# A change to a kernel

A Trainium2 kernel in Tile. Each change is traced through the code before it is run; then its result is given, and at the end why.

## The inputs

The reference program's inputs, by name, type and shape:

~~~text
x: float32 [16, 112, 256]
ctx_1024: float32 [16, 375, 256]
mask_BxS2_bf1: bool [16, 375]
mask_1x1xSxS2_ik1: int32 [1, 1, 112, 375]
g_xattn: float32 [4]
g_ffn: float32 [4]
L0_xattn_wq: float32 [256, 256]
L0_xattn_bq: float32 [256]
L0_xattn_wk: float32 [256, 256]
L0_xattn_bk: float32 [256]
L0_xattn_wv: float32 [256, 256]
L0_xattn_bv: float32 [256]
L0_xattn_ln_g: float32 [256]
L0_xattn_ln_b: float32 [256]
L0_xattn_kan_base_w: float32 [256, 256]
L0_xattn_kan_spline_w: float32 [256, 256, 8]
L0_xattn_kan_spline_scaler: float32 [256, 256]
L0_ffn_Wq: float32 [256, 256]
L0_ffn_routers: float32 [255, 256]
L0_ffn_leaf_keys: float32 [256, 256]
L0_ffn_leaf_values: float32 [256, 256]
L0_ffn_Wout_w: float32 [256, 256]
L0_ffn_Wout_b: float32 [256]
L1_xattn_Wq: float32 [1024, 256]
L1_xattn_Wkv: float32 [2048, 256]
L1_xattn_Wout: float32 [256, 1024]
L1_xattn_b_out: float32 [256]
L1_ffn_w1: float32 [8, 256, 128]
L1_ffn_b1: float32 [8, 128]
L1_ffn_w2: float32 [8, 128, 256]
L1_ffn_b2: float32 [8, 256]
L1_ffn_centroids: float32 [8, 256]
L1_ffn_w_route: float32 [8, 256]
L2_xattn_Wq: float32 [256, 256]
L2_xattn_bq: float32 [256]
L2_xattn_Wk: float32 [256, 256]
L2_xattn_bk: float32 [256]
L2_xattn_Wv: float32 [256, 256]
L2_xattn_bv: float32 [256]
L2_xattn_Wo: float32 [256, 256]
L2_xattn_bo: float32 [256]
L2_ffn_ln_w: float32 [256]
L2_ffn_Wg: float32 [256, 8]
L2_ffn_bg: float32 [8]
L2_ffn_W1a: float32 [8, 256, 1024]
L2_ffn_b1a: float32 [8, 1024]
L2_ffn_W1b: float32 [8, 256, 1024]
L2_ffn_b1b: float32 [8, 1024]
L2_ffn_W2: float32 [8, 1024, 256]
L2_ffn_b2: float32 [8, 256]
L3_xattn_Wq: float32 [256, 256]
L3_xattn_bq: float32 [256]
L3_xattn_Wk: float32 [256, 256]
L3_xattn_bk: float32 [256]
L3_xattn_Wv: float32 [256, 256]
L3_xattn_bv: float32 [256]
L3_xattn_Wo: float32 [256, 256]
L3_xattn_bo: float32 [256]
L3_ffn_w1: float32 [8, 704, 256]
L3_ffn_w2: float32 [8, 256, 704]
L3_ffn_w3: float32 [8, 704, 256]
L3_ffn_new_w1: float32 [1, 704, 256]
L3_ffn_new_w2: float32 [1, 256, 704]
L3_ffn_new_w3: float32 [1, 704, 256]
L3_ffn_gate_weight: float32 [8, 256]
L3_ffn_new_gate_weight: float32 [1, 256]
L3_ffn_gate_bias: float32 [1]
~~~

## The kernel

This version passes the check below. Parts that the changes do not touch are left out, as marked.

~~~python
from contextlib import ExitStack
import numpy as np
import concourse.bacc as bacc
import concourse.bass as bass
import concourse.tile as tile
from concourse import mybir
from concourse._compat import with_exitstack
from concourse.bass_utils import run_bass_kernel_spmd
from concourse.masks import make_identity, make_upper_triangular
F32 = mybir.dt.float32
U8 = mybir.dt.uint8
BF16 = mybir.dt.bfloat16
# ... lines 13 to 16 left out
PSUM = bass.MemoryType.PSUM
P = 128
NB, S, KV, D = 16, 112, 375, 256
KC = 125
T = NB * S
NT = T // P
HT = NT // 2
GT = 4 * S
# ... lines 25 to 36 left out
_COLS = {}
def _col_layout():
    at = 0
# ... lines 40 to 47 left out
NCOL = _col_layout()
_ROWS = {}
def _row_layout():
    at = 0
# ... lines 52 to 58 left out
NROW = _row_layout()
C_M8, C_M9, C_KT, C_COS, C_SIN = 0, 64, 145, 520, 632
C_CEN = 744
NCON = 752
@with_exitstack
def flamingo_kernel(ctx, tc, a, out):
    nc = tc.nc
    const = ctx.enter_context(tc.tile_pool(name="const", bufs=1))
# ... lines 67 to 69 left out
    filler, fill_pairs = [], False
    psum = None
    def banks(tag):
        return tc.tile_pool(name=f"{tag}ps", bufs=2, space=PSUM)
# ... lines 74 to 88 left out
        return psum.tile([P, 512], F32, tag="mm", name=name, bufs=1)
# ... lines 90 to 93 left out
    rows = const.tile([P, NROW], F32, name="rows")
    nc.scalar.dma_start(rows, a["rows"].partition_broadcast(P))
    cols = const.tile([P, NCOL], F32, name="cols")
# ... lines 97 to 109 left out
        at, n = _COLS[name]
        return cols[:, at + i:at + i + 1]
    def cmat(name, k, n):
        at, _ = _COLS[name]
        return cols[:, at + k * n:at + (k + 1) * n]
    def row(name, parts=P):
        at, n = _ROWS[name]
# ... lines 117 to 126 left out
    lnp = ctx.enter_context(tc.tile_pool(name="lnp", bufs=3))
# ... lines 128 to 137 left out
    def free(inst):
# ... lines 139 to 184 left out
    def norm_rows(n, bank, tr=None, act=True, scale_by=None, keep=None, h=None):
# ... lines 186 to 188 left out
        tp = bank(f"tp{n}")
        if len(tp.shape) == 2:
            tp = tp[:, :D].rearrange("p (c t) -> p c t", c=2)
        for c in range(2):
            (tr or nc.tensor.transpose)(tp[:, c, :], h[:, c * P:(c + 1) * P], ident)
        if scale_by is not None:
            for c in range(2):
                nc.scalar.activation(
                    hT[:, c, n * P:(n + 1) * P], tp[:, c, :], AF.Identity,
                    scale=col(scale_by, c),
# ... lines 199 to 206 left out
    def mm2(dst, lhs, rhs, mm=None):
        for k in range(2):
            (mm or nc.tensor.matmul)(dst, lhs(k), rhs(k), start=(k == 0), stop=(k == 1))
    def spin(dst, n, src=None, mm=None):
        for _ in range(n):
            (mm or nc.tensor.matmul)(
                dst, ident, rows[:, :dst.shape[1]] if src is None else src, start=True, stop=True
            )
    def gated_add(pool, n, ps, g, bias):
        src = ps
        if bias is not None:
            t = pool.tile([P, D], F32, tag="oadd", name=f"oadd{n}", bufs=2)
            nc.vector.tensor_tensor(t, ps, bias, ALU.add)
            src = t
        nc.vector.scalar_tensor_tensor(x[:, n, :], src, g, x[:, n, :], ALU.mult, ALU.add)
    first_cb = const.tile([P, 2, KV], F32, name="first_cb")
    def context(pool, tag, b, bufs=2):
        if b == 0 and tag in ("a0", "a1"):
            if tag == "a0":
                nc.sync.dma_start(first_cb, cv[:, :, :KV])
            return first_cb
        cb = pool.tile([P, 2, KV], F32, tag="cb", name=f"{tag}cb{b}", bufs=bufs)
        nc.sync.dma_start(cb, cv[:, :, b * KV:(b + 1) * KV])
        return cb
# ... lines 231 to 291 left out
    def attention8(pool, pp, tag, hd, nu, qb, wq, wk, wv, q_out, k_out, unit_done,
                   mask_of=None, beside=(), divide=True, on_act=False, by_act=(0, 1), first=None, extra=None, calm=None):
# ... lines 294 to 296 left out
        units = NB * nu
        made = {}
        def bank(name):
            return pp.tile([P, 512], F32, tag="fm", name=f"{tag}{name}", bufs=3)
        pin = tc.keep_in_program_order
        def mm(*args, **kw):
            pin(nc.tensor.matmul(*args, **kw))
        def tr(*args):
# ... lines 305 to 307 left out
        def both(dst, lhs, rhs):
            for k in range(2):
                mm(dst, lhs(k), rhs(k), start=(k == 0), stop=(k == 1))
        def kv_tasks(w):
            b, un = divmod(w, nu)
            def k_part(c, act):
                if c == 0:
                    if un == 0:
                        made["cb", b] = context(pool, tag, b)
                    made["kT", w] = pool.tile(
                        [P, nc_, KV], F32, tag="kT", name=f"{tag}kT{w}", bufs=2
                    )
                ps = bank(f"kps{w}_{c}")
                both(ps[:, :KV], lambda k: wk(k, un * nc_ + c), lambda k: made["cb", b][:, k, :])
                pin(k_out(made["kT", w][:, c, :], ps[:, :KV], c, act))
            def v_part(i, act):
                if i == 0:
                    made["v", w] = pool.tile([KC, 3, W], F32, tag="v", name=f"{tag}v{w}", bufs=3)
                ps = bank(f"vps{w}_{i}")
                both(ps[:KC, :W], lambda k: made["cb", b][:, k, i * KC:(i + 1) * KC],
                     lambda k: wv(k, un))
# ... lines 329 to 331 left out
        def q_tasks(G):
            n = qb * S
            def q_part(c, act):
                if c == 0:
                    made["qT", G] = pool.tile(
                        [P, nu * nc_, n], F32, tag="qT", name=f"{tag}qT{G}", bufs=2
                    )
                ps = bank(f"qps{G}_{c}")
                both(ps[:, :n], lambda k: wq(k, c), lambda k: hT[:, k, G * n:(G + 1) * n])
                pin(q_out(made["qT", G][:, c, :], ps[:, :n], c, G, act))
# ... lines 342 to 345 left out
        def scores(w, half):
            b, un = divmod(w, nu)
            if mask_of is not None and un == 0 and half == 0:
                made["nm"] = mask_of(b)
# ... lines 350 to 352 left out
            pe = pool.tile([S, 4, KV], F32, tag="pe", name=f"{tag}pe{w}_{half}", bufs=2)
            made["pe", w, half] = pe
            for p in range(2):
                sc = pp.tile([P, 2, 512], F32, tag="sc", name=f"{tag}sc{w}_{half}{p}", bufs=2)
                made["sc", p] = sc
                for j in range(2):
                    c, p0 = where(4 * half + 2 * p + j)
                    mm(sc[:S, j, :KV], made["qT", b // qb][p0:p0 + hd, un * nc_ + c, qs],
                       made["kT", w][p0:p0 + hd, c, :], start=True, stop=True)
            for p in range(2):
                sc = made["sc", p]
                mx = pool.tile([S, 2], F32, tag="mx", name=f"{tag}mx{w}_{half}{p}", bufs=3)
                made["mx", p] = mx
                if mask_of is None:
                    pin(nc.vector.tensor_reduce(mx, sc[:S, :, :KV], AX.X, ALU.max, negate=True))
                else:
                    for j in range(2):
                        pin(nc.vector.tensor_tensor_reduce(
                            pe[:, 2 * p + j, :], sc[:S, j, :KV], made["nm"], 1.0, FMAX, ALU.add,
                            ALU.min, mx[:, j:j + 1],
                        ))
        def exponentials(w, half, p):
            pe, sc, mx = made["pe", w, half], made["sc", p], made["mx", p]
            sums = made["sums", w][:, 4 * half + 2 * p:4 * half + 2 * p + 2]
            for j in range(2):
                e = pe[:, 2 * p + j, :]
                pin(nc.scalar.activation(
                    e, sc[:S, j, :KV] if mask_of is None else e, AF.Exp, bias=mx[:, j:j + 1],
# ... lines 381 to 389 left out
        def by_keys(w, half, p):
            pe = made["pe", w, half]
            if p == 0:
                made["pT", w, half] = pool.tile(
                    [KC, 4, 3 * S], F32, tag="pT", name=f"{tag}pT{w}_{half}", bufs=2
                )
            pT = made["pT", w, half]
            for h in (2 * p, 2 * p + 1):
                tp = bank(f"tp{w}_{half}{h}")
                for i in range(3):
                    tr(tp[:KC, i * S:(i + 1) * S], pe[:, h, i * KC:(i + 1) * KC], ident[:S, :S])
                copy(pT[:, h, :], tp[:KC, :3 * S], h in by_act)
        def values(w, half):
            if half == 0:
                made["po", w] = pp.tile([P, 512], F32, tag="po", name=f"{tag}po{w}", bufs=1)
            po, pT, v = made["po", w], made["pT", w, half], made["v", w]
            side = min(hc, 4)
            for h0 in range(0, 4, side):
                for i in range(3):
                    for h in range(h0, h0 + side):
                        hu = 4 * half + h
                        c, p0 = where(hu)
                        mm(po[p0:p0 + hd, c * S:(c + 1) * S], v[:, i, hu * hd:(hu + 1) * hd],
                           pT[:, h, i * S:(i + 1) * S], start=i == 0, stop=i == 2)
            if half == 1:
                b, un = divmod(w, nu)
                return unit_done(b, un, po, made["sums", w], bank, mm, tr)
# ... lines 417 to 419 left out
        for t in (first(bank, tr) if first else []) + q_tasks(0):
            t(False)
        beside = list(beside)
        late, asked = [], []
        steps = [(w, half) for w in range(units) for half in range(2)]
        group = nu * qb
        for s in range(len(steps) + 1):
            if s < len(steps):
                w, half = steps[s]
                if half == 0:
                    if w % group == 0 and w + group < units:
                        asked = q_tasks(w // group + 1)
                    n = -(-nu * nc_ // group)
                    if extra:
                        late += extra(w, bank, tr)
                    late += asked[:n]
                    asked = asked[n:]
                    if w + 1 < units:
# ... lines 438 to 458 left out
            for t in beside[:2]:
                t()
            beside = beside[2:]
            if calm:
                calm.pop(0)()
# ... lines 464 to 467 left out
    def to_slots(dst, src, second=nc.sync):
        for h in range(8):
            p0 = 32 * (h % 4)
            pin = free if second is nc.sync else pinned
            pin((second if h % 2 else nc.sync).dma_start(dst[p0:p0 + 16, h // 4::2, :], src[16 * h:16 * h + 16, :, :]))
    half_on = [(r // 16) * 16 + (r + 8) % 16 for r in range(32)]
    def rotary_parts(pool, tag, dst, src, cos, sin, sign, pin=free):
        rot = []
        def shuffle():
            rot.append(pool.tile(list(src.shape), F32, tag="rot", name=f"rot{tag}", bufs=1))
            pin(nc.vector.stream_shuffle(rot[0], src, half_on))
        return [
            shuffle,
            lambda: pin(nc.vector.scalar_tensor_tensor(
                rot[0], rot[0], sign, sin, ALU.mult, ALU.mult)),
            lambda: pin(nc.vector.scalar_tensor_tensor(dst, src, sign, cos, ALU.mult, ALU.mult)),
            lambda: pin(nc.vector.tensor_tensor(dst, dst, rot[0], ALU.add)),
        ]
    def kv_store(tag):
        k = dram.tile([NB, P, 2, KV], F32, name=f"{tag}ks")
        v = dram.tile([NB, KC, 3, 512], F32, name=f"{tag}vs")
        return k, v
# ... lines 490 to 517 stand in the diff
                    held["kp"] = ps_pair(f"{tag}kps{b}")
                ps = held["kp"][:, c, :]
            else:
                ps = ps_pt(f"{tag}kps{b}_{c}")
            kc = held["kc"]
# ... lines 523 to 529 stand in the diff
                    held["vp"] = ps_pair(f"{tag}vps{b}")
                ps = held["vp"][:, i0 // 2, :]
            else:
                ps = (ps_o if n == 2 else ps_mm)(f"{tag}vps{b}_{i0}")
            for i in range(n):
                mm2(ps[:KC, i * D:(i + 1) * D],
                    lambda k: held["cb"][:, k, (i0 + i) * KC:(i0 + i + 1) * KC], wv)
            vt = vts[b % 2]
            nc.scalar.copy(
                vt[:, i0:i0 + n, :, :16],
# ... lines 540 to 546 stand in the diff
                     lambda b=b: v_part(b, 0, 2), lambda b=b: v_part(b, 2, 1)]
        return todo
    empty = const.tile([P, D], F32, name="empty")
    nc.vector.memset(empty, 0.0)
    def query_slots(pool, tag):
        return pool.tile([P, 4, T], F32, name=f"{tag}qT", bufs=1)
    def zero_slots(qT, G):
        pinned(nc.vector.memset(qT[:, :, G * GT:(G + 1) * GT], 0.0))
    def k_tiles(pool, tag):
        return [pool.tile([P, 4, KV], F32, name=f"{tag}kT{i}", bufs=1) for i in range(3)]
    def v_tiles(pool, tag):
        return [pool.tile([KC, 3, 512], F32, name=f"{tag}v{i}", bufs=1) for i in range(3)]
    def load_k(kTs, store, b):
        to_slots(kTs[b % 3], store[0][b])
    def load_v(vs_, store, b):
        pinned(nc.sync.dma_start(vs_[b % 3], store[1][b]))
    def first_keys(kTs, store):
        for t in kTs:
            pinned(nc.vector.memset(t, 1.0))
        for b in range(2):
            load_k(kTs, store, b)
    def query_group(pool, tag, qT, wq, q_out, G, ps=None, mm=None, later=None):
        qc = pool.tile([P, 2, GT], F32, tag="qc", name=f"{tag}qc{G}", bufs=2)
        if ps is None:
            ps = ps_pair(f"{tag}qps{G}")
        for c in range(2):
            mm2(ps[:, c, :GT], lambda k: wq(k, c), lambda k: hT[:, k, G * GT:(G + 1) * GT], mm)
        todo = list(q_out(qc, ps, G) or ())
        todo.append(lambda: to_slots(
            qT[:, :, G * GT:(G + 1) * GT], qc, nc.sync if mm else nc.scalar))
# ... lines 577 to 581 left out
    def moments_at(*at):
        return lambda *_: moments(*at, pinned)
    def roots_at(*at):
        return lambda *_: roots(*at, pinned)
    hs = {}
    def scaled_at(n):
        return lambda *_: hs.update({n + i: scaled(n + i, pinned) for i in range(2)})
    def rows_at(n, m=2, scale_by=None):
        def task(room, three, mm, tr):
            ps = room()
            for i in range(m):
                norm_rows(n + i, lambda _: ps[:, 2 * i:2 * i + 2, :], tr, scale_by=scale_by,
                          h=hs.pop(n + i))
        return task
    both = const.tile([P, NT, 16], F32, name="both")
    class Outcome:
        def __init__(self, wo, g, rms, scale_by, w, E, bias, store, with_x):
            self.wo, self.g, self.rms, self.scale_by = wo, g, rms, scale_by
            self.w, self.E, self.bias, self.store, self.with_x = w, E, bias, store, with_x
        def add(self, n, ps, mm=None, pin=free):
            for i in range(2):
                for c in range(2):
                    mm2(ps[:, 2 * i + c, :], lambda k: hT[:, k, (n + i) * P:(n + i + 1) * P],
                        lambda k: self.wo[:, k, c * P:(c + 1) * P], mm)
            xs = x[:, n:n + 2, :].rearrange("p i (c d) -> p (i c) d", c=2)
            pin(nc.vector.scalar_tensor_tensor(xs, ps, self.g, xs, ALU.mult, ALU.add))
        def scale(self, i, pin=free):
            hs[i] = scaled(i, pin)
            nc.sync.dma_start(self.store[0][i * P:(i + 1) * P, :], hs[i])
            if self.with_x:
                nc.sync.dma_start(self.store[1][i * P:(i + 1) * P, :], x[:, i, :])
        def route(self, n, ps, mm=None, pin=free):
            E = self.E
            for i in range(2):
                for k in range(2):
                    (mm or nc.tensor.matmul)(
                        ps[:, 16 * i:16 * i + E], hT[:, k, (n + i) * P:(n + i + 1) * P],
                        self.w(k), start=k == 0, stop=k == 1,
                    )
            pin(nc.vector.tensor_tensor(
# ... lines 622 to 643 stand in the diff
            self.parts[i]()
        def rest(self, tag, bias):
            n = NT - 2
            ps = ps_pair(f"{tag}ops").rearrange("p i (j d) -> p (i j) d", d=P)[:, 2:6, :]
            self.add(n, ps)
            bias[n // 2]()
            moments(n, 2)
            roots(n, 2, rms=self.rms)
            for i in range(n, n + 2):
# ... lines 653 to 661 stand in the diff
            for t in ts:
                nc.vector.memset(t, fill)
            return ts
        mxs = fixed([S, 4, 32], "mx", 3, 0.0)
        mi = pp.tile([P, 512], F32, name=f"{tag}mi", bufs=1)
        M_MX, M_PO, M_OD, M_OT, M_END = 0, S, 2 * S, 2 * S + P, 3 * S + P
        tiles = {}
        def mm(*args, **kw):
            tc.keep_in_program_order(nc.tensor.matmul(*args, **kw))
        def tr(*args):
            tc.keep_in_program_order(nc.tensor.transpose(*args))
        def cols_of(b):
            return slice(b * S, (b + 1) * S)
        def scores(u):
            b, gr = divmod(u, 4)
            kT, mx = kTs[b % 3], mxs[u % 3]
            sc = tiles["sc"] = pp.tile([P, 4, 512], F32, tag="sS", name=f"{tag}sc{u}", bufs=1)
            for j in range(4):
                p0 = 32 * j
                mm(sc[:S, j, :KV], qT[p0:p0 + 32, gr, cols_of(b)], kT[p0:p0 + 32, gr, :],
                   start=True, stop=True)
            for j in range(spins[0] if u < 6 else 0):
                spin(sc[:, j % 4, KV + 1:KV + 1 + P], 1, None, mm)
            if nm is None:
                pinned(nc.vector.tensor_reduce(mx[:, :, 16], sc[:S, :, :KV], AX.X, ALU.min))
            else:
                for j in range(4):
                    ms = pool.tile([S, KV], F32, tag="ms", name=f"{tag}ms{u}_{j}", bufs=2)
                    pinned(nc.vector.tensor_tensor_reduce(
                        ms, sc[:S, j, :KV], nm, 1.0, FMAX, ALU.add, ALU.min, mx[:, j, 16:17]
                    ))
        def maxima(u):
            b, gr = divmod(u, 4)
            tr(mi[:, M_MX:M_MX + S], mxs[u % 3].rearrange("p h r -> p (h r)"), ident[:S, :S])
            qa = pool.tile([P, S], F32, tag="qa", name=f"{tag}qa{u}", bufs=3)
            nc.vector.tensor_tensor(
                qa, mi[:, M_MX:M_MX + S], qT[:, gr, cols_of(b)], ALU.subtract
            )
            tiles["qa", u] = qa
        def by_keys(r):
            heads = range(3 * r, min(3 * r + 3, 4 * units))
            n = len(heads)
            st = pp.tile([P, 3, 512], F32, tag="sT", name=f"{tag}st{r}", bufs=1)
            if maskT is not None:
                for i in range(n):
                    mm(st[:KC, i, :3 * S], ident_b[:KC, :KC], maskT, start=True, stop=False)
            for c in range(3):
                for i, h in enumerate(heads):
                    kT, qa, p0 = kTs[h // 16 % 3], tiles["qa", h // 4], 32 * (h % 4)
                    mm(st[:KC, i, c * S:(c + 1) * S],
                       kT[p0:p0 + 32, h // 4 % 4, c * KC:(c + 1) * KC], qa[p0:p0 + 32, :],
                       start=maskT is None, stop=maskT is None or c == 2)
            pT = pool.tile([KC, 3, 3 * S], F32, tag="pT", name=f"{tag}pT{r}", bufs=4)
            nc.scalar.activation(pT[:, :n, :], st[:KC, :n, :3 * S], AF.Exp)
            tiles["pT", r] = pT
        def values(u):
            v = vs_[u // 4 % 3]
            for c in range(3):
                for h in range(4 * u, 4 * u + 4):
                    p0, hb = 32 * (h % 4), h % 16
                    mm(mi[p0:p0 + 32, M_PO:M_PO + S], v[:, c, 32 * hb:32 * hb + 32],
                       tiles["pT", h // 3][:, h % 3, c * S:(c + 1) * S],
# ... lines 724 to 726 left out
            tiles["od", u] = od
        def by_queries(u):
            tr(mi[:S, M_OD:M_OD + P], tiles["od", u], ident)
        def normalise(u):
# ... lines 731 to 733 left out
            if u % 2 == 0:
                tiles["o", u // 2] = pool.tile([S, P], F32, tag="o", name=f"{tag}o{u}", bufs=2)
            o = tiles["o", u // 2][:, u % 2 * 64:u % 2 * 64 + 64]
# ... lines 737 to 739 left out
            )
        def by_rows(w):
            b, c = divmod(w, 2)
            tr(mi[:, M_OT:M_OT + S], tiles["o", w], ident[:S, :S])
            nc.scalar.copy(oT[:, c, cols_of(b)], mi[:, M_OT:M_OT + S])
        rounds = {}
        for r in range(-(-4 * units // 3)):
            k, i = divmod(r, 4)
            rounds[3 * k + (2, 3, 4, 4)[i], (1, 1, 0, 1)[i]] = r
        if spins[1]:
            sc = pp.tile([P, 4, 512], F32, tag="sS", name=f"{tag}spin", bufs=1)
            spin(sc[:, 0, :], spins[1], None, mm)
        for s in range(units + 6):
# ... lines 753 to 776 stand in the diff
                t()
            if s % 4 == 2 and b + 2 < NB:
                load_k(kTs, store, b + 2)
            if s % 4 == 3 and b + 2 < NB:
                if b == 0:
                    pinned(nc.vector.memset(vs_[2][:, 0, :1], 0.0))
                load_v(vs_, store, b + 2)
    def outcome_bias(pool, tag, wo, bv_at, bias, g):
        bvc = pool.tile([P, 2], F32, name=f"{tag}bvc", bufs=1)
        nc.sync.dma_start(bvc, a["rows"][bv_at:bv_at + D].rearrange("(c p) -> p c", p=P))
        ps = ps_mm(f"{tag}bias")
        mm2(ps[:, :D], lambda k: bvc[:, k:k + 1].to_broadcast([P, P]), lambda k: wo[:, k, :])
        brow = pool.tile([P, D], F32, name=f"{tag}brow", bufs=1)
        nc.vector.tensor_tensor(brow, ps[:, :D], row(bias), ALU.add)
# ... lines 791 to 819 left out
    def row_store(tag):
        rs = dram.tile([T + P, D], F32, name=f"{tag}rows")
# ... lines 822 to 825 left out
    def dispatch(pool, keep, tag, one, two, gates, n_e):
# ... lines 827 to 847 left out
        if not filler:
# ... lines 849 to 916 left out
        if filler:
            fill(len(filler))
# ... lines 919 to 937 left out
    def expert_blocks(
        pool, keep, tag, n_e, weights, chunks, biased, ei, tok, gs, dst, scale_by=None, hooks=None,
    ):
        rs, acc = dst
        nf = len(chunks)
        def block(b):
            e = nc.values_load(
                ei[0:1, b:b + 1], engines=[mybir.EngineType.SP], min_val=0, max_val=n_e - 1,
                skip_runtime_bounds_check_because="clamped to n_e - 1; a count is not negative",
            )
            wa, wb, w2, bias = weights(e, b)
# ... lines 949 to 963 left out
            for c in range(2):
                src = tp[:, c * BK:(c + 1) * BK]
                if scale_by is None:
                    nc.vector.tensor_copy(xT[:, c, :], src)
                else:
                    nc.vector.tensor_scalar(xT[:, c, :], src, col(scale_by, c), None, ALU.mult)
            hid = pool.tile([P, nf, BK], F32, tag="hid", name=f"{tag}hid{b}", bufs=2)
            for f2 in range(0, nf, 2):
                ab = ps_pair(f"{tag}ab{b}_{f2}")
# ... lines 973 to 977 left out
                for f in range(f2, min(f2 + 2, nf)):
                    fn = chunks[f][1]
                    pa, pb = (ab[:fn, f - f2, j * BK:(j + 1) * BK] for j in range(2))
                    s = pool.tile([P, BK], F32, tag="gs", name=f"{tag}gs{b}_{f}", bufs=3)
                    if biased:
                        nc.scalar.activation(s[:fn], pa, AF.Silu, bias=bias(0, f))
                        nc.vector.scalar_tensor_tensor(
                            hid[:fn, f, :], pb, bias(1, f), s[:fn], ALU.add, ALU.mult
# ... lines 986 to 991 left out
            for i in range(2):
                for f, (f0, fn) in enumerate(chunks):
# ... lines 994 to 1001 left out
            for t in (hooks or {}).get(b, ()):
# ... lines 1003 to 1025 left out
    with tc.tile_pool(name="yT", bufs=1) as yTp:
        yT = yTp.tile([P, 2, T], F32, name="yT")
        wq, wk, wv, wbase = (w3(w_l0, i * 512, D) for i in range(4))
        with tc.tile_pool(name="l0x", bufs=2) as pool:
            bqv = pool.tile([P, 2], F32, name="bqv", bufs=1)
            at = _ROWS["bv0"][0]
            nc.scalar.dma_start(bqv, a["rows"][at:at + D].rearrange("(c p) -> p c", p=P))
            nc.vector.tensor_tensor(
                bqv, bqv, cols[:, _COLS["bq0"][0]:_COLS["bq0"][0] + 2], ALU.add
# ... lines 1035 to 1037 left out
            y = pool.tile([S, NB, D], F32, name="y", bufs=1)
            ready, calm, made0 = [], [], []
            ymv = pool.tile([S, NB, 2], F32, name="ymv", bufs=1)
            yrs = pool.tile([S, NB], F32, name="yrs", bufs=1)
            def q_out0(dst, ps, c, G, act):
                if c == 0:
                    res[G] = pool.tile([P, 2, GT], F32, tag="res", name=f"res{G}", bufs=2)
                tc.keep_in_program_order(
                    nc.scalar.activation(res[G][:, c, :], ps, AF.Identity, bias=bqv[:, c:c + 1])
# ... lines 1047 to 1050 left out
            def k_out0(dst, ps, c, act):
                if act:
                    return nc.scalar.activation(dst, ps, AF.Identity, bias=col("bk0", c))
                return nc.vector.tensor_scalar(dst, ps, col("bk0", c), None, ALU.add)
            def unit_done0(b, un, po, sums, bank, mm, tr):
                made0[:] = bank, tr
# ... lines 1057 to 1059 left out
                def by_queries(act):
                    ps = bank(f"yps{b}")
                    for i, src in enumerate((yo, res[b // 4][:, :, qs])):
                        for c in range(2):
                            at = i * D + c * P
                            tr(ps[:S, at:at + P], src[:, c, :], ident)
# ... lines 1066 to 1073 left out
                    calm.append(lambda: stats_of_y(b))
                    for f, last in ends.items():
                        if last == b:
                            at = slice(f, b + 1)
                            calm.append(lambda: inv_sqrt(
# ... lines 1079 to 1095 left out
            def turned_y(b):
                bank, tr = made0
# ... lines 1098 to 1107 left out
            behind = [(4, 5, 6), (7, 8), (9, 10), (11, 12), (13,)]
# ... lines 1109 to 1111 left out
            with tc.tile_pool(name="a0ps", bufs=1, space=PSUM) as pp:
                attention8(
# ... lines 1114 to 1116 left out
                    first=lambda bank, tr: norm0(-1, bank, tr), extra=norm0, calm=calm,
# ... lines 1118 to 1130 left out
        kv_at = kv_stage.enter_context(tc.tile_pool(name="kv2", bufs=2, side="right"))
# ... lines 1132 to 1144 left out
        with tc.tile_pool(name="kan", bufs=2) as pool:
            two_col = pool.tile([P, 1], F32, name="two_col", bufs=1)
            nc.vector.memset(two_col, 2.0)
            for t0 in range(0, T, 256):
# ... lines 1149 to 1160 left out
                for j in range(8):
                    u = pool.tile([P, 512], F32, tag="u", name=f"u{t0}_{j}", bufs=3)
                    nc.scalar.activation(
                        u.rearrange("p (c t) -> p c t", c=2), yb, AF.Abs,
                        bias=con[:, C_CEN + j:C_CEN + j + 1], scale=2.5,
                    )
                    ab = pool.tile([P, 2, 512], F32, tag="ab", name=f"ab{t0}_{j}", bufs=3)
                    nc.vector.tensor_scalar(ab[:, 1, :], u, -1.0, 0.0, ALU.add, ALU.min)
                    nc.scalar.activation(ab[:, 0, :], u, AF.Relu, bias=two_col, scale=-1.0)
                    sq = pool.tile([P, 2, 512], F32, tag="sq", name=f"sq{t0}_{j}", bufs=2)
                    nc.scalar.activation(sq, ab, AF.Square)
                    nc.vector.tensor_tensor(ab, ab, sq, ALU.mult)
                    sp = pool.tile([P, 2, 256], F32, tag="sp", name=f"sp{t0}_{j}", bufs=3)
                    nc.vector.scalar_tensor_tensor(
                        sp.rearrange("p c t -> p (c t)"), ab[:, 1, :], 4.0, ab[:, 0, :],
                        ALU.mult, ALU.add,
                    )
                    add_terms(sp, lambda c: w_sp[c][:, j * D:(j + 1) * D], False, j == 7)
# ... lines 1179 to 1193 left out
    nc.sync.dma_start(first_cb, cv[:, :, :KV])
    w_l1x = [load_w(n) for n in ("w_l1q", "w_l1k", "w_l1v", "w_l1o")]
    with tc.tile_pool(name="l0f", bufs=1) as pool:
        for half in range(2):
            qT = pool.tile([P, 2, HT * P], F32, tag="qT", name=f"fq{half}")
            gl = pool.tile([P, HT, 2 * P], F32, tag="gl", name=f"gl{half}")
            gr = pool.tile([P, HT, 2 * P], F32, tag="gr", name=f"gr{half}")
            for s0 in range(0, HT * P, GT):
                for c in range(2):
                    ps = ps_mm(f"fqp{half}_{s0}_{c}")
# ... lines 1204 to 1206 left out
                    nc.vector.tensor_copy(qT[:, c, s0:s0 + GT], ps[:, :GT])
            for n in range(HT):
                ps = ps_pt(f"fg{half}_{n}")
                mm2(ps[:, :255], lambda k: qT[:, k, n * P:(n + 1) * P], lambda k: wr[:, k, :255])
# ... lines 1211 to 1216 left out
            lp = [
                pool.tile([P, HT, 2 * P], F32, tag=f"lp{i}", name=f"lp{half}_{i}") for i in range(2)
# ... lines 1219 to 1232 left out
            for c in range(2):
                for n0 in range(0, HT, 4):
                    m = min(4, HT - n0)
                    tp = ps_pt(f"ltp{half}_{c}_{n0}")
# ... lines 1237 to 1242 left out
            for s0 in range(0, HT * P, GT):
                for c in range(2):
                    ps = ps_mm(f"frp{half}_{s0}_{c}")
# ... lines 1246 to 1248 left out
            for n in range(HT):
                ps = ps_pt(f"fop{half}_{n}")
# ... lines 1251 to 1256 left out
    fill(len(filler))
# ... lines 1258 to 1271 left out
    def route1(n, bank, mm=nc.tensor.matmul):
        ps = bank(f"r1_{n}")
        for k in range(2):
            mm(ps[:, :16], hT[:, k, n * P:(n + 1) * P], wr1[:, k, :], start=k == 0, stop=k == 1)
        nc.vector.tensor_copy(both[:, n, :], ps[:, :16])
    stage.close()
    with tc.tile_pool(name="l1x", bufs=2) as pool, tc.tile_pool(
        name="a1ps", bufs=1, space=PSUM
    ) as pp:
        wq, wk, wv = (w.rearrange("p (k n) -> p k n", k=2) for w in w_l1x[:3])
        wo = w_l1x[3].rearrange("p (k n) -> p k n", k=8)
        def mask1(b):
            mu = pool.tile([S, KV], U8, tag="mu", name=f"mu{b}", bufs=2)
            nc.sync.dma_start(mu, a["mask1"][b].partition_broadcast(S))
            nm = pool.tile([S, KV], F32, tag="nm", name=f"nm{b}", bufs=2)
            nc.vector.tensor_scalar(nm, mu, -FMAX, FMAX, ALU.mult, ALU.add)
            return nm
        def q_out1(dst, ps, c, G, act):
# ... lines 1290 to 1296 left out
        def key_rotations(pool):
            tabs = pool.tile([P, 2, KV], F32, name="tabs", bufs=1)
            for h in range(8):
                for i in range(2):
                    nc.gpsimd.dma_start(
                        tabs[16 * h:16 * h + 16, i, :],
                        a["con"][16 * i:16 * i + 16, C_KT:C_KT + KV],
                    )
            held = {}
            def start(b, c):
                held[b, c] = pool.tile([P, KV], F32, tag="kraw", name=f"kraw{b}_{c}", bufs=3)
                nc.gpsimd.dma_start(held[b, c], store_kv2[0][b, :, c, :])
            def turn(b, c):
                k = held[b, c]
                for part in rotary_parts(
                        pool, f"k{b}_{c}", k, k, tabs[:, 0, :], tabs[:, 1, :], 1.0, pinned):
                    part()
                nc.gpsimd.dma_start(kr_store[b, :, c, :], k)
            todo, halves = [], [(b, c) for b in range(NB) for c in range(2)]
            for h in halves[:2]:
                start(*h)
            for i, h in enumerate(halves):
                ahead = halves[i + 2:i + 3]
                parts = [(n, i // 3) for n in all3][i % 3:i % 3 + 1] if i < 27 else []
                todo += [lambda ahead=ahead: [start(*n) for n in ahead],
# ... lines 1322 to 1324 left out
        def norm1(n, bank, tr):
            if n in (7, 11):
                norm_stats(n, 4 if n == 7 else 3)
            norm_rows(n, bank, tr)
        oT1, added, turned = {}, [], []
        def unit_done1(b, un, po, sums, bank, mm, tr):
# ... lines 1331 to 1341 left out
            def tile_of(n, act):
                ps = bank(f"ops{n}")
                for k in range(8):
                    mm(ps[:, :D], oT1[n][:, k, :], wo[:, k, :], start=k == 0, stop=k == 7)
# ... lines 1346 to 1348 left out
            if un == 1:
                todo += [lambda act, n=n: normed(n, 1, bank, tr) for n in added]
                todo += [lambda act, n=n: route1(n, bank, mm) for n in turned]
# ... lines 1352 to 1354 left out
        attention8(
            pool, pp, "a1", 64, 2, 2, lambda k, c: wq[:, k, c * P:(c + 1) * P],
            lambda k, c: wk[:, k, c * P:(c + 1) * P],
            lambda k, un: wv[:, k, un * 512:(un + 1) * 512],
            q_out1, k_out1, unit_done1, mask1, key_rotations(pool), on_act=True,
            extra=lambda w, bank, tr: [
                lambda act: norm1(HT + w - 1, bank, tr)] if 1 <= w <= HT else [],
# ... lines 1362 to 1374 left out
    q_at = q_stage.enter_context(tc.tile_pool(name="l2q", bufs=1, side="right"))
# ... lines 1376 to 1382 left out
    def q_out2(qc, ps, G):
        for c in range(2):
            nc.scalar.activation(
                qc[:, c, :], ps[:, c, :GT], AF.Identity, bias=b2x[:, 0, c:c + 1]
# ... lines 1387 to 1391 left out
        for c in range(2):
            four = qc[:, c, :].rearrange("p (b t) -> p b t", b=4)
            parts += rotary_parts(
                q_at, f"q{G}_{c}", four, four, cos, sin, -1.0, pinned if G > 1 else free
            )
        return parts
    def queries2(G, *args):
        query_group(
            q_at, "a2", a2qT, lambda k, c: wqs[:, k, c * P:(c + 1) * P], q_out2, G, *args
        )
    with tc.tile_pool(name="l1f", bufs=2) as pool:
# ... lines 1403 to 1416 left out
        for e, t0, tn in [(e, *b) for e in range(late) for b in BLOCKS] + [
                (e, *b) for b in BLOCKS for e in range(late, E1)]:
            ps = ps_mm(f"e1h{e}_{t0}") if (t0 // 512 + e) % 2 else ps_o(f"e1h{e}_{t0}")
            mm2(ps[:, :tn], lambda k: w1[:, e, k, :], lambda k: hT[:, k, t0:t0 + tn])
            hid = pool.tile([P, 512], F32, tag="hid", name=f"e1d{e}_{t0}", bufs=3)
            nc.scalar.activation(hid[:, :tn], ps[:, :tn], AF.Gelu, bias=col("b1", e))
            for i in range(tn // P):
                n = t0 // P + i
                po = ps_pt(f"e1o{e}_{n}")
# ... lines 1426 to 1429 left out
            for _ in range(2 if e else 1):
                if gated:
                    gated.pop(0)()
            if t0 + tn == T and e < late:
# ... lines 1434 to 1437 left out
                if e == 1:
                    prepare = outcome_bias(
# ... lines 1440 to 1444 left out
                queries2(t0 // 512 - 1)
    outcome2 = Outcome(
        w3(w_l2o, 0, D), g_x(2), True, "lnw", lambda k: cmat("wg", k, E2), E2, row("bg"), store2,
        False,
    )
    with tc.tile_pool(name="l2x", bufs=2) as pool:
        turns = {2: [], 3: []}
        def group2(G):
            return lambda room, three, mm, tr: queries2(G, three(), mm, turns[G])
        def later_tiles():
            at = {s: [moments_at(8 + s, 1)] for s in range(6)}
            for first, n, m in ((4, 8, 4), (8, 12, 2)):
                parts = root_parts(n, m, pinned)
                for i in range(4):
                    at.setdefault(first + i, []).append(parts[i])
# ... lines 1460 to 1484 stand in the diff
            lg = both[:, :, :E2]
            one, two = chosen(pool, lg, E2)
            gates = softmax_of(pool, lg, two, E2, g_f(2), keep)
            ei, tok, gs = dispatch(pool, keep, "d2", one, two, gates, E2)
        fill(len(filler))
        kv_stage.close()
        q_at = q_stage.enter_context(tc.tile_pool(name="l3q", bufs=1, side="right"))
        wq3s = q_at.tile([P, 2, D], F32, name="wq3s", bufs=1)
        def load_wq3(k):
            for odd in range(2):
                at = 512 * k + D * odd
                nc.sync.dma_start(
# ... lines 1497 to 1507 left out
        maskT = q_at.tile([KC, 3 * S], BF16, name="maskT", bufs=1)
        some = q_at.tile([P, S], F32, name="some", bufs=1)
        def prepare3():
            first_keys(a3k, store_kv3)
            at = _COLS["bqP"][0]
            nc.vector.tensor_tensor(bqs, cols[:, at:at + 2], cols[:, at + 2:at + 4], ALU.add)
# ... lines 1514 to 1521 left out
            nc.vector.tensor_scalar(maskT, ps[:KC, :3 * S], -MASKED, None, ALU.mult)
# ... lines 1523 to 1531 left out
        b_src = a["cols"][:, b_at:b_at + 128].rearrange("p (j e f) -> p j e f", j=2, e=E2)
        def weights2(e, b):
            ts = []
            for tag, n in (("wa", "w_l2e1a"), ("wb", "w_l2e1b"), ("wc", "w_l2e2")):
                w = wslot(f"{tag}2_{b}")
                nc.sync.dma_start(w, a[n][bass.ds(e, 1)].rearrange("o p n -> (o p) n"))
                ts.append(w)
            bias = biases.tile([P, 2, 1, 8], F32, tag="bias", name=f"bias2_{b}")
            nc.sync.dma_start(bias, b_src[:, :, bass.ds(e, 1), :])
            wa, wb = (t.rearrange("p (k n) -> p k n", k=2) for t in ts[:2])
            w2_ = ts[2].rearrange("p (f n) -> p f n", f=8)
            return wa, wb, w2_, lambda j, f: bias[:, j, 0, f:f + 1]
        with tc.tile_pool(name="l2f", bufs=2) as pool:
            biases = pool
            prepare = []
# ... lines 1547 to 1551 left out
            expert_blocks(
                pool, keep, "b2", E2, weights2, [(f * P, P) for f in range(8)], True, ei, tok, gs,
                store2, "lnw", {
                    0: [sums_begin], 3: [lambda: prepare.extend(prepare3())],
                    **{4 + G: [lambda G=G: zero_slots(a3qT, G)] for G in range(4)},
# ... lines 1557 to 1564 left out
    outcome3 = Outcome(
        wo3, g_x(3), False, None, lambda k: cmat("wgate", k, E3), E3, row("bgate"), store3, True,
    )
    with tc.tile_pool(name="l3x", bufs=2) as pool:
        a3v = v_tiles(pool, "a3")
        def q_out3(qc, ps, G):
# ... lines 1571 to 1576 left out
                ))
        def queries3(G, *args):
            query_group(
                pool, "a3", a3qT, lambda k, c: wq3s[:, k, c * P:(c + 1) * P], q_out3, G, *args
            )
        def group3(G):
            return lambda room, three, mm, tr: queries3(G, three(), mm)
        spin(ps_pair("spin3")[:, 0, :], 12)
        for n in (0, 2):
            normed(n, 2, ps_pt, by_act=True)
        queries3(0)
        for b in range(2):
            load_v(a3v, store_kv3, b)
# ... lines 1590 to 1603 stand in the diff
    psum = stage.enter_context(banks("l3f"))
    with tc.tile_pool(name="l3k", bufs=1) as keep:
        with tc.tile_pool(name="l3r", bufs=2) as pool:
            outcome3.rest("a3", prepare)
            spin(ps_mm("spin4")[:, :256], 10, hT[:, 1, T - 256:])
            sg = pool.tile([P, NT, E3], F32, name="sg", bufs=1)
            nc.vector.tensor_scalar(sg, both[:, :, :E3], -88.0, None, ALU.max)
            nc.scalar.activation(sg, sg, AF.Exp, scale=-1.0)
            nc.vector.tensor_scalar(sg, sg, 1.0, None, ALU.add)
            nc.vector.reciprocal(sg, sg)
            one, two = chosen(pool, sg, E3)
            nc.vector.tensor_tensor(sg, sg, two, ALU.mult)
            tmp = pool.tile([P, NT], F32, name="gsum", bufs=1)
            normalised(sg, tmp, E3, g_f(3), 1e-20)
            ei, tok, gs = dispatch(pool, keep, "d3", one, two, sg, E3)
        def weights3(e, b):
            ts = []
            for n in ("w1", "w3"):
                w = wslot(f"{n}_{b}")[:, :2 * HID]
                nc.sync.dma_start(w, all3[n][bass.ds(e, 1)].rearrange("o p n -> (o p) n"))
                ts.append(w.rearrange("p (k n) -> p k n", k=2))
# ... lines 1625 to 1629 left out
        with tc.tile_pool(name="l3f", bufs=2) as pool:
# ... lines 1631 to 1657 left out
def _constants():
    con = np.zeros((P, NCON), np.float32)
    for at, n in ((C_M8, 8), (C_M9, 9)):
# ... lines 1661 to 1663 left out
    ang = np.arange(KV, dtype=np.float32)[:, None] * inv[None, :]
# ... lines 1665 to 1667 left out
    con[:, C_KT:C_KT + KV] = np.tile(np.concatenate([cos, sin]), (4, 1))
# ... lines 1669 to 1671 left out
def _lay_out(i):
    g = {k: np.asarray(v) for k, v in i.items()}
    c = _rows_in_chunks
    out = {
        "x": g["x"].reshape(T, D),
        "ctxT": g["ctx_1024"].reshape(NB * KV, D).T,
        "mask1": g["mask_BxS2_bf1"].view(np.uint8),
        "mask3": g["mask_1x1xSxS2_ik1"].reshape(S, KV),
        "con": _constants(),
    }
    out["w_l0"] = np.concatenate(
        [c(g["L0_xattn_" + n].T) for n in ("wq", "wk", "wv", "kan_base_w")], axis=1
# ... lines 1684 to 1698 left out
    wq, wk = g["L2_xattn_Wq"].T, g["L2_xattn_Wk"].T
    bq, bk = g["L2_xattn_bq"], g["L2_xattn_bk"]
# ... lines 1701 to 1703 left out
    out["w_l2b"] = np.concatenate(
        [c(_in_slots(wk, wk[:, rot])), c(g["L2_xattn_Wv"].T), c(g["L2_xattn_Wo"].T)], axis=1
# ... lines 1706 to 1719 left out
    cols = {
# ... lines 1721 to 1724 left out
        "bkC": _columns(_in_slots(bk, bk[rot])),
# ... lines 1726 to 1730 left out
    out["cols"] = np.concatenate([cols[n] for n in _COLS], axis=1)
    rows = {
# ... lines 1733 to 1738 left out
    out["rows"] = np.concatenate([rows[n] for n in _ROWS])
# ... lines 1740 to 1743 left out
def kernel(**inputs):
    nc = bacc.Bacc("TRN2", target_bir_lowering=False, num_devices=1)
    arrays, args = {}, {}
    for name, v in _lay_out(inputs).items():
        arrays[f"in_{name}"] = v
        args[name] = nc.dram_tensor(
# ... lines 1750 to 1755 left out
    return r.results[0]["out_0"].reshape(NB, S, D)
~~~

## The check

Each version is built for the chip and then run in the instruction-level simulator with its race detector on. The run must end, and the outputs must be finite and agree with the reference within bounds. A version can fail by a data race, a semaphore race, a deadlock, NaN or inf, wrong values, a read of memory that it has not written, or a refusal by the build. The simulator fills memory that was never written with NaN and refuses most reads of bytes that still belong to an earlier tile. Tile gives a tile its slot at its first write; tiles of one tag take their slots in the order in which the code first writes them, while other ready work may be reordered; a deadlock over slots is found when the kernel is built. The race detector takes semaphore waits and drains, with what follows from them, as order. Queue order serves between TensorE's matmuls and transposes, except in the row-tile case below; on another engine it does not order a compute instruction's write after an earlier compute instruction's read, whatever the distance. It also counts as data races, when nothing orders them, two engines on one PSUM bank and 32-partition quadrant, reads included; two matmuls from different row tiles of one tiling mode into one bank and quadrant; and two Pool instructions in which different Q7 cores both read or both write the same 16 partitions, the cores being counted from each operand's start partition. A wait on an engine's compute instruction covers its earlier compute instructions. Most reads of SBUF or PSUM bytes last written under another tensor's name are refused, padding included.

## Change 1, to the kernel above

~~~diff
--- before.py
+++ after.py
@@ -490,28 +490,30 @@
     store_kv2, store_kv3 = kv_store("a2"), kv_store("a3")
     kr_store = dram.tile([NB, P, 2, KV], F32, name="krs")
     NB3 = 6
-    def keys_and_values3(pool, tag, batches):
+    def keys_and_values3(pool, tag, batches, ahead=0):
         wkv = pool.tile([P, 1024], F32, name=f"{tag}w", bufs=1)
         nc.sync.dma_start(wkv, a["w_l3"][:, 1024:])
         wk, wv = (w3(wkv, i * 512, D) for i in range(2))
         at = _COLS["bk3"][0]
         return keys_and_values(
             pool, tag, lambda k, c: wk[:, k, c * P:(c + 1) * P], lambda k: wv[:, k, :],
-            cols[:, at:at + 2], store_kv3, batches,
+            cols[:, at:at + 2], store_kv3, batches, ahead,
         )
     def fill(n=1):
         for _ in range(n):
             if filler:
                 filler.pop(0)()
-    def keys_and_values(pool, tag, wk, wv, bk, store, batches):
+    def keys_and_values(pool, tag, wk, wv, bk, store, batches, ahead=0):
         ks, vs = store
         vts = [pool.tile([KC, 3, 16, 32], F32, name=f"{tag}v{i}", bufs=1) for i in range(2)]
         for t in vts:
             nc.gpsimd.memset(t, 1.0)
         held = {}
+        store_queue = nc.scalar if ahead else nc.sync
+        cbs = [context(pool, tag, b, ahead) for b in batches] if ahead else []
         def k_part(b, c):
             if c == 0:
-                held["cb"] = context(pool, tag, b, 3)
+                held["cb"] = cbs.pop(0) if ahead else context(pool, tag, b, 3)
                 held["kc"] = pool.tile([P, 2, KV], F32, tag="kc", name=f"{tag}kc{b}", bufs=2)
             if fill_pairs:
                 if c == 0:
@@ -523,7 +525,7 @@
             mm2(ps[:, :KV], lambda k: wk(k, c), lambda k: held["cb"][:, k, :])
             nc.scalar.activation(kc[:, c, :], ps[:, :KV], AF.Identity, bias=bk[:, c:c + 1])
             if c == 1:
-                nc.sync.dma_start(ks[b], kc)
+                store_queue.dma_start(ks[b], kc)
         def v_part(b, i0, n):
             if fill_pairs:
                 if i0 == 0:
@@ -540,7 +542,7 @@
                 ps[:KC, :n * D].rearrange("p (i h e) -> p i h e", i=n, h=16),
             )
             if i0:
-                nc.sync.dma_start(vs[b], vt.rearrange("p i h e -> p i (h e)"))
+                store_queue.dma_start(vs[b], vt.rearrange("p i h e -> p i (h e)"))
         todo = []
         for b in batches:
             todo += [lambda b=b: k_part(b, 0), lambda b=b: k_part(b, 1),
@@ -622,22 +624,22 @@
                 both[:, n:n + 2, :E], ps[:, :32].rearrange("p (i e) -> p i e", i=2)[:, :, :E],
                 self.bias.unsqueeze(1).to_broadcast([P, 2, E]), ALU.add,
             ))
-        def tasks(self, between, behind, bias):
-            for n, at in zip(range(0, NT - 2, 2), (23, 31, 39, 47, 55, 63)):
-                last = at == 63
-                between.setdefault(at, []).append(
+        def tasks(self, at, to, behind, bias):
+            for n, at_n in zip(range(0, NT - 2, 2), at):
+                add_at, rows, route_at = at_n
+                to.setdefault(add_at, []).append(
                     lambda room, three, mm, tr, n=n: self.add(n, room(), mm, pinned))
                 todo = [bias[n // 2], moments_at(n, 1), moments_at(n + 1, 1)]
                 todo += [lambda n=n, i=i: self.part(n, i, pinned) for i in range(4)]
                 todo += [lambda n=n + i: self.scale(n, pinned) for i in range(2)]
                 for i, t in enumerate(todo):
-                    behind.setdefault(64 + i // 3 if last else at + 1 + i, []).append(t)
-                for i in range(2):
-                    between.setdefault(at + (4 if last else 10) + i, []).append(
-                        rows_at(n + i, 1, self.scale_by))
-                between.setdefault(at + (6 if last else 13), []).append(
+                    s = add_at + 1 + min(i, 7)
+                    behind.setdefault(min(s, 64 + i // 3), []).append(t)
+                for i, s in enumerate(rows):
+                    m = 2 // len(rows)
+                    to.setdefault(s, []).append(rows_at(n + i, m, self.scale_by))
+                to.setdefault(route_at, []).append(
                     lambda room, three, mm, tr, n=n: self.route(n, room()[:, 2, :], mm, pinned))
-            return between, behind
         def part(self, n, i, pin):
             if i == 0:
                 self.parts = root_parts(n, 2, pin, self.rms)
@@ -653,9 +655,9 @@
                 self.scale(i)
                 norm_rows(i, ps_pt, scale_by=self.scale_by, h=hs.pop(i))
             self.route(n, ps_o(f"{tag}r"))
-    def attention16(pool, pp, tag, qT, kTs, vs_, store, nm=None, maskT=None, tasks=({}, {}), spins=(0, 0)):
+    def attention16(pool, pp, tag, qT, kTs, vs_, store, nm=None, maskT=None, tasks=({}, {}, {}), spins=(0, 0)):
         units = 4 * NB
-        between, behind = tasks
+        between, amid, behind = tasks
         oT = hT
         def fixed(shape, name, n, fill):
             ts = [pool.tile(shape, F32, name=f"{tag}{name}{i}", bufs=1) for i in range(n)]
@@ -753,24 +755,40 @@
             b = s // 4
             if s < units:
                 scores(s)
-            def room():
-                if s >= units:
-                    tiles["sc"] = pp.tile([P, 4, 512], F32, tag="sS", name=f"{tag}sp{s}", bufs=1)
-                return tiles["sc"][:, :, KV + 1:KV + 1 + P]
+            def three():
+                return pp.tile([P, 3, 512], F32, tag="sT", name=f"{tag}bt{s}_{len(tiles)}", bufs=1)
+            def free_bank():
+                if "free" not in tiles:
+                    tiles["free"] = pp.tile([P, 4, 512], F32, tag="sS", name=f"{tag}fr", bufs=1)
+                    tiles["next"] = 0
+                tiles["next"] += 1
+                return tiles["free"][:, tiles["next"] % 4, :].rearrange("p (c t) -> p c t", c=4)
+            def bank():
+                return free_bank() if s >= units else three()[:, 0, :].rearrange(
+                    "p (c t) -> p c t", c=4)
+            def beside():
+                return free_bank() if s >= units else tiles["sc"][:, :, KV + 1:KV + 1 + P]
+            def amidst():
+                for t in amid.get(s, ()):
+                    t(beside, three, mm, tr)
             for t in between.get(s, ()):
-                t(room, lambda: pp.tile([P, 3, 512], F32, tag="sT", name=f"{tag}bt{s}", bufs=1), mm, tr)
+                t(bank, three, mm, tr)
             if (s, 0) in rounds:
                 by_keys(rounds[s, 0])
             if 4 <= s < units + 4:
                 values(s - 4)
+            if (s, 0) in rounds:
+                amidst()
             if (s, 1) in rounds:
                 by_keys(rounds[s, 1])
+            if (s, 0) not in rounds:
+                amidst()
+            if s >= 6 and s % 2 == 0:
+                by_rows(s // 2 - 3)
             if 4 <= s < units + 4:
                 by_queries(s - 4)
             if 1 <= s < units + 1:
                 maxima(s - 1)
-            if s >= 6 and s % 2 == 0:
-                by_rows(s // 2 - 3)
             if 4 <= s < units + 4:
                 normalise(s - 4)
             for t in behind.get(s, ()):
@@ -1460,25 +1478,26 @@
             for n in range(8, 14):
                 at.setdefault(min(n, 12), []).append(
                     lambda n=n: hs.update({n: scaled(n, pinned)}))
-            for G, first in ((2, 14), (3, 22)):
+            for G, first in ((2, 15), (3, 23)):
                 for i in range(9):
                     at.setdefault(first + min(i, 7), []).append(lambda G=G: turns[G].pop(0)())
             return at
         stage.close()
+        amid, behind = {10: [rows_at(8)], 13: [rows_at(10)], 16: [rows_at(12)]}, later_tiles()
+        outcome2.tasks(
+            ((22, (34,), 37), (31, (43,), 46), (40, (52,), 64), (49, (58,), 64),
+             (55, (64,), 65), (61, (67,), 69)),
+            amid, behind, prepare)
         with tc.tile_pool(name="a2ps", bufs=1, space=PSUM) as pp:
             attention16(
                 pool, pp, "a2", a2qT, a2k, a2v, store_2,
-                tasks=outcome2.tasks(
-                    {9: [rows_at(8, 1)], 10: [rows_at(9, 1)], 11: [rows_at(10, 1)],
-                     12: [rows_at(11, 1)], 13: [rows_at(12, 1)], 14: [group2(2), rows_at(13, 1)],
-                     17: [group2(3)]},
-                    later_tiles(), prepare),
+                tasks=({14: [group2(2)], 17: [group2(3)]}, amid, behind),
                 spins=(6, 0),
             )
     q_stage.close()
     psum = stage.enter_context(banks("l2f"))
     kv_at = kv_stage.enter_context(tc.tile_pool(name="kv3", bufs=2, side="right"))
-    filler += keys_and_values3(kv_at, "k3b", range(NB3, NB))
+    filler += keys_and_values3(kv_at, "k3b", range(NB3, NB), NB - NB3)
     with tc.tile_pool(name="l2k", bufs=1) as keep:
         with tc.tile_pool(name="l2r", bufs=2) as pool:
             outcome2.rest("a2", prepare)
@@ -1590,14 +1609,19 @@
         moments(4, NT - 4, pinned)
         roots(4, NT - 4, pinned)
         stage.close()
+        between = {
+            2: [rows_at(4)], 3: [rows_at(6)], 5: [group3(1)], 6: [rows_at(8)],
+            8: [rows_at(10)], 9: [group3(2)], 11: [rows_at(12)], 12: [group3(3)],
+        }
+        behind = {s: [scaled_at(n)] for s, n in ((1, 4), (2, 6), (5, 8), (7, 10), (10, 12))}
+        outcome3.tasks(
+            ((18, (29, 30), 32), (27, (38, 39), 41), (36, (47, 48), 50), (45, (56, 57), 59),
+             (54, (65, 66), 68), (63, (67, 68), 69)),
+            between, behind, prepare)
         with tc.tile_pool(name="a3ps", bufs=1, space=PSUM) as pp:
             attention16(
                 pool, pp, "a3", a3qT, a3k, a3v, store_kv3, off, maskT,
-                outcome3.tasks({
-                    2: [rows_at(4)], 3: [rows_at(6)], 5: [group3(1)], 6: [rows_at(8)],
-                    8: [rows_at(10)], 9: [group3(2)], 11: [rows_at(12)], 12: [group3(3)],
-                }, {s: [scaled_at(n)] for s, n in ((1, 4), (2, 6), (5, 8), (7, 10), (10, 12))},
-                prepare),
+                (between, {}, behind),
                 spins=(8, 5),
             )
     q_stage.close()
~~~

### Trace

1. Hunks in order.
- `keys_and_values3` and `keys_and_values` gain `ahead`. With it, all `cb` tiles ([128, 2, 375] fp32) load at once with `bufs=ahead`, and the stores to `ks` and `vs` leave from ScalarE's queue.
- `Outcome.tasks` takes explicit steps (add, rows, route) and fills `to` and `behind`.
- `attention16` gets a third table `amid`, and `three`, `free_bank`, `bank`, `beside` (PSUM tags `sT`, `sS`). `by_rows` moves ahead of `by_queries` (tile `mi`).
- `later_tiles`: `turns` start at 15 and 23.
- a2: row and outcome tasks go into `amid`, rows in pairs.
- k3b is called with `ahead` = 10.
- a3: outcome tasks go into `between`, on new steps.

2. Prefetch. `range(6, 16)` gives ten tiles for ten slots, each written by `nc.sync.dma_start(cb, ...)` before `cbs.pop(0)` hands it out, in batch order, so no load waits for a slot. The tag grows from about 3 × 3000 to about 10 × 3000 bytes, about 21000 more per partition. Much of the other live pools is left out, so the SBUF total cannot be formed. A plain fp32 SBUF-to-DRAM copy is legal from ScalarE's queue, as the Trainium skill's "DMA: Bandwidth & Descriptors" gives ACT the hardware descriptor path. `ks` and `vs` are pool tiles, so Tile places the completion waits ahead of `load_k` and `load_v`.

3. PSUM space. `mi` 1 bank, `sS` 4, `sT` 3: eight. `three` and `free_bank` reuse these tags at the same shapes. Nothing grows.

4. Is the attention output complete when `add` reads `hT`? `by_rows(w)` runs at s = 2w + 6, so batch b is complete at s = 4b + 8. The pairs n = 0, 2, 4, 6, 8, 10 end at tokens 255, 511, 767, 1023, 1279, 1535, in batches 2, 4, 6, 9, 11, 13, complete at 16, 24, 32, 44, 52, 60. a2 adds at 22, 31, 40, 49, 55, 61; a3 at 18, 27, 36, 45, 54, 63. Each add is later than its bound.

5. `behind` against rows. For `add_at` 22, items 0..8 land on 23..30, 30, so both scales are at 30 and rows at 34. For 49: scales 57, rows 58. For 55: scales 63, rows 64, route 65. For 61: 62, 63, 64, 65, 65, 65, 66, 66, 66; rows 67, route 69. In a3, 54 gives scales 62, rows 65 and 66, route 68; 63 gives 64, 64, 64, 65, 65, 65, 66, 66, 66, rows 67 and 68, route 69. The loop ends at s = 69, so every task runs, and each `hs.pop` follows its scale. Does `self.parts` get replaced early? a2 uses it at 53..56, 59..62, 65..66; a3 at 58..61, 65..66. The ranges are disjoint. With `rows` of length 1, m = 2 covers n and n + 1; with length 2, m = 1 each.

6. `bank()` in a3 below step 64 is bank 0 of a fresh `sT` tile, viewed [128, 4, 128]. `add` runs four groups, each `start=(k == 0)` then stop, one after another. The Trainium skill's "PSUM — Partial Sum Buffer" says a starting matmul clears the bits of the bank but not the data, so finished chunks survive and no two groups are open at once. `route` writes columns 0..E and 16..16+E of chunk 2 and reads `[:, :, :E]` only. Each step under 64 calls `three()` at most once, so the names differ. The task's read releases the slot for `by_keys`, traced after it; that read depends only on earlier-traced work.

7. `free_bank`. a2 step 64 holds route 4, route 6, rows 8, on banks 1, 2, 3; then 65 takes bank 0, 67 bank 1, 69 bank 2. The tile takes the `sS` slot once the reduce of `sc63` is done, and each task reads only what it wrote under the name `fr`. Transposes and evacuations share one bank inside one tile, where Tile orders engines by bank. The late routes read `hT` tiles 4..7, last written by rows at 52 and 58; `by_rows` is past those columns.

8. `beside()` in a2 gives columns 376..503 of `sc`'s four banks, first used at step 10, after the spins (`u < 6`). The writes follow the reduce of that step on the same tile, and the next `sc` waits for their readers.

9. Moved `by_rows(w)` reads `o[w]`, finished by `normalise(2w + 1)` at s = 2w + 5, one step earlier. It writes `M_OT`, apart from `M_OD` and `M_MX`, in the single tile `mi`. `normalise(2w + 2)` takes the other of two `o` slots.

10. Queries in a2. `group2(2)` at 14 reads tokens 896..1343, tiles 7..10; the changed rows for tiles 8..11 are written at 10 and 13. `group2(3)` at 17 reads tiles 10..13, written by 16. `turns` pop at 15..22 and 23..30, nine each, ahead of scores 32 and 48.

11. Live `hs` tiles in a2. `scaled` runs at `min(n, 12)`: 8, 9, 10, 11, then 12 and 13 at step 12. Rows at 10 free tiles 8 and 9. Rows for 10 and 11 now come at step 13, so at the end of step 12 tiles 10, 11, 12, 13 are live: four, where the old steps held two. Can the fourth wait for ever? The transposes of tile 10 write `sc13`'s banks, so they follow `pinned(nc.vector.tensor_reduce(mx[:, :, 16], ...))` of step 13. If `scaled(13, pinned)` is a VectorE instruction whose tag has three slots, it stands before that reduce and waits on those transposes, a cycle found at build. `lnp` is printed with `bufs=3`, but `scaled`, its pool, slot count and engine are left out, so the cycle is not established. In the outcome tasks and in a3 at most two are live.

12. Weighing. The printed lines show no fault that is certain: data order, PSUM use and task steps all close. Two risks stay open. First is a slot deadlock from four live `hs` tiles at step 12, which needs both three slots and VectorE. Second is a refusal for the added bytes. Among the riskiest new accesses that the code settles is the n = 10 `add` of a2 at step 61, closed by `by_rows(s // 2 - 3)` at s = 60. The forecast is a narrow pass, with deadlock the likeliest failure.

Verdict before the run: it passes the check (chance of passing: 50 in 100).

### Result

The version deadlocked.

~~~text
DeadlockException: Deadlock detected!
Tile h13_12108 (needed by I-12109, InstTensorScalarPtr from kernel.py::181) is waiting for a slot of tag 'h' of pool 'lnp' (bufs=3); all of that tag's slots are held by h10_12009, h11_12061, h12_12106.
If the tiles on a line above must be live at the same time, raise bufs= for their tag or give some of them another tag.
  line 1777, in kernel: with tile.TileContext(nc) as tc:
~~~

## Trying a fix

Step 11 found this cycle: h13 is the fourth live tile, while h10, h11 and h12 hold all three slots of tag `h` in `lnp`. InstTensorScalarPtr I-12109 settles the open engine question. Tile 13 has to be scaled after step 13's rows, without a fourth slot.

~~~diff
--- before.py
+++ after.py
@@ -1477,5 +1477,5 @@
                     at.setdefault(first + i, []).append(parts[i])
             for n in range(8, 14):
-                at.setdefault(min(n, 12), []).append(
+                at.setdefault(n, []).append(
                     lambda n=n: hs.update({n: scaled(n, pinned)}))
             for G, first in ((2, 15), (3, 23)):
~~~

Tile 13 is now scaled in `behind` at step 13, after the rows of 10 and 11 and after the reduce those transposes wait for. At most three `h` tiles are live, and rows 12 and 13 still follow at 16. Its moments and roots end by step 11, so its inputs are ready. A fault hidden behind this deadlock could still fail it; a pass is somewhat likelier. Chance of passing: 66 in 100.

The patched version passed the check.

The run confirms that scaling tile 13 at step 13, behind that step's rows, ends the deadlock, and that the added bytes fit; it was not run on a chip. The patch cures the fault and keeps every line of the change, giving up only one step of tile 13's lead. "Settles the open engine question" goes too far: the message prints an instruction type and no engine, so VectorE stays likely.

## Why change 1 failed

The rule that decides the case comes from the message: a tag's tile waits while its `bufs` slots are all held. The wait becomes a deadlock when the release of every one of those slots is itself ordered after the waiting write. Here tile 10's transposes follow the reduce of step 13, as do those of tiles 11 and 12, and the write of h13 was placed at step 12; that it is pinned on the same engine ahead of that reduce is inferred, since the body of `scaled` is left out. Before the change, `rows_at(10, 1)` at step 11 and `rows_at(11, 1)` at step 12 ran ahead of that step's two scales, so two tiles were live at its end. The change deferred both to `13: [rows_at(10)]` and left `min(n, 12)` as it stood.

On a chip. The build stops while the instructions are being ordered, so no program exists and nothing reaches a chip.

The trace in hindsight. Step 11 counted correctly ("tiles 10, 11, 12, 13 are live: four") and described the likely cycle, then stopped at "the cycle is not established". Step 12 went wrong in its weighing: "The forecast is a narrow pass" needed a fourth slot, or an engine other than VectorE, and no printed line points to either.

The body of `scaled` is left out, but the printed code narrowed the question. `scaled(n, pinned)` takes no pool argument, so its tile likely comes from a kernel-wide pool. The printed ones are `const` with `bufs=1` and `lnp` with `bufs=3`, both short of four. The passing kernel held only two tiles at the end of step 12. That evidence ranked deadlock above a pass.

The second risk, the added bytes of `cb`, stands unchanged in the patched version and was no fault.

To carry over. When a change moves a tile's consumer to a later step of a pinned schedule, recount the live tiles of that tag at each step against its `bufs`, including producers the diff leaves untouched. A count above `bufs` forecasts a slot deadlock where the waiting first write is ordered ahead of work that the release of every held slot needs; otherwise the write may merely wait for the slot.
